# Score-bound reduction as one matmul, half-row output stores, and a simplified engine-order search in the attention and FFN layer kernel

A Trainium2 kernel in raw Bass for eight cores, reviewed for correctness before it was run.

## The reference

~~~python
import numpy as np
import jax
import jax.numpy as jnp
def _softmax(x, axis=-1):
    return jax.nn.softmax(x, axis=axis)
def _gelu(x):
    return jax.nn.gelu(x, approximate=True)
def _silu(x):
    return jax.nn.silu(x)
def _sigmoid(x):
    return jax.nn.sigmoid(x)
def _layernorm(x, axis=-1, eps=1e-5):
    m = jnp.mean(x, axis=axis, keepdims=True)
    v = jnp.var(x, axis=axis, keepdims=True)
    return (x - m) / jnp.sqrt(v + eps)
def _scatter_add(tgt, idx, src, axis=0):
    return tgt.at[idx].add(src)
def _segment_sum(src, seg, n):
    return jax.ops.segment_sum(src, seg, n)
kernel_name = 'mk_seq_preln_d1_jaxref_1024_8031fb'
def setup_inputs(seed: int = 0):
    np.random.seed(seed)
    _w = jnp.asarray
    def _L0_attn_setup():
        import jax, jax.numpy as jnp
        import numpy as np
        import math
        D_MODEL = 1024
        N_HEADS = 16
        DECAY_SCALE = 0.25
        def power_law_mask(n, decay_scale):
            i = jnp.arange(n)[:, None]
            j = jnp.arange(n)[None, :]
            delta = (i - j).astype(jnp.float32)
            decay = jnp.where(delta > 0, -decay_scale * jnp.log(jnp.maximum(delta, 1.0)), 0.0)
            return jnp.where(j > i, -jnp.inf, decay)
        key = jax.random.key(seed)
        ks = jax.random.split(key, 9)
        B, N, D = (2, 2048, D_MODEL)
        s = 1.0 / math.sqrt(D)
        return {'x': jax.random.normal(ks[0], (B, N, D), dtype=jnp.float32), 'Wq': jax.random.normal(ks[1], (D, D), dtype=jnp.float32) * s, 'bq': jnp.zeros((D,), dtype=jnp.float32), 'Wk': jax.random.normal(ks[2], (D, D), dtype=jnp.float32) * s, 'bk': jnp.zeros((D,), dtype=jnp.float32), 'Wv': jax.random.normal(ks[3], (D, D), dtype=jnp.float32) * s, 'bv': jnp.zeros((D,), dtype=jnp.float32), 'Wo': jax.random.normal(ks[4], (D, D), dtype=jnp.float32) * s, 'bo': jnp.zeros((D,), dtype=jnp.float32)}
    _L0_attn_in = _L0_attn_setup()
    def _L0_ffn_setup():
        import jax, jax.numpy as jnp
        import numpy as np
        OUT_FEATURES = 512
        IN_FEATURES = 512
        def _unfold_tt(G1, G2):
            W = jnp.einsum('abcd,cefg->abefdg', G1, G2)
            return W.reshape(OUT_FEATURES, IN_FEATURES)
        key = jax.random.key(seed)
        ks = jax.random.split(key, 5)
        std = np.sqrt(2.0 / IN_FEATURES).astype(np.float32)
        x = jax.random.normal(ks[0], (8, 4096, 2 * IN_FEATURES), dtype=jnp.float32)
        G1_R = jax.random.uniform(ks[1], (1, 32, 4, 32), jnp.float32, -std, std)
        G2_R = jax.random.uniform(ks[2], (4, 16, 1, 16), jnp.float32, -std, std)
        G1_I = jax.random.uniform(ks[3], (1, 32, 4, 32), jnp.float32, -std, std)
        G2_I = jax.random.uniform(ks[4], (4, 16, 1, 16), jnp.float32, -std, std)
        bias_real = jnp.zeros((OUT_FEATURES,), jnp.float32)
        bias_imag = jnp.zeros((OUT_FEATURES,), jnp.float32)
        return {'x': x, 'G1_R': G1_R, 'G2_R': G2_R, 'G1_I': G1_I, 'G2_I': G2_I, 'bias_real': bias_real, 'bias_imag': bias_imag}
    _L0_ffn_in = _L0_ffn_setup()
    _d = {
        "L0_attn_x": _L0_attn_in["x"],
        "L0_attn_Wq": _L0_attn_in["Wq"],
        "L0_attn_bq": _L0_attn_in["bq"],
        "L0_attn_Wk": _L0_attn_in["Wk"],
        "L0_attn_bk": _L0_attn_in["bk"],
        "L0_attn_Wv": _L0_attn_in["Wv"],
        "L0_attn_bv": _L0_attn_in["bv"],
        "L0_attn_Wo": _L0_attn_in["Wo"],
        "L0_attn_bo": _L0_attn_in["bo"],
        "L0_ffn_G1_R": _L0_ffn_in["G1_R"],
        "L0_ffn_G2_R": _L0_ffn_in["G2_R"],
        "L0_ffn_G1_I": _L0_ffn_in["G1_I"],
        "L0_ffn_G2_I": _L0_ffn_in["G2_I"],
        "L0_ffn_bias_real": _L0_ffn_in["bias_real"],
        "L0_ffn_bias_imag": _L0_ffn_in["bias_imag"],
    }
    _x0 = _d["L0_attn_x"]
    _d["L0_attn_x"] = jax.random.normal(jax.random.fold_in(jax.random.key(seed), 1), (8, 2048, 1024), dtype=_x0.dtype)
    del _x0
    return _d
def reference(L0_attn_x, L0_attn_Wq, L0_attn_bq, L0_attn_Wk, L0_attn_bk, L0_attn_Wv, L0_attn_bv, L0_attn_Wo, L0_attn_bo, L0_ffn_G1_R, L0_ffn_G2_R, L0_ffn_G1_I, L0_ffn_G2_I, L0_ffn_bias_real, L0_ffn_bias_imag):
    def _L0_attn_ref(x, Wq, bq, Wk, bk, Wv, bv, Wo, bo):
        import jax, jax.numpy as jnp
        import numpy as np
        import math
        D_MODEL = 1024
        N_HEADS = 16
        DECAY_SCALE = 0.25
        def power_law_mask(n, decay_scale):
            i = jnp.arange(n)[:, None]
            j = jnp.arange(n)[None, :]
            delta = (i - j).astype(jnp.float32)
            decay = jnp.where(delta > 0, -decay_scale * jnp.log(jnp.maximum(delta, 1.0)), 0.0)
            return jnp.where(j > i, -jnp.inf, decay)
        B, N, D = x.shape
        H = N_HEADS
        dk = D // H
        def proj(W, b):
            return (x @ W + b).reshape(B, N, H, dk).transpose(0, 2, 1, 3)
        Q, K, V = (proj(Wq, bq), proj(Wk, bk), proj(Wv, bv))
        scores = jnp.einsum('bhnd,bhmd->bhnm', Q, K) / jnp.sqrt(jnp.float32(dk))
        scores = scores + power_law_mask(N, DECAY_SCALE)[None, None]
        attn = jax.nn.softmax(scores, axis=-1)
        out = jnp.einsum('bhnm,bhmd->bhnd', attn, V)
        out = out.transpose(0, 2, 1, 3).reshape(B, N, D)
        return out @ Wo + bo
    def _L0_ffn_ref(x, G1_R, G2_R, G1_I, G2_I, bias_real, bias_imag):
        import jax, jax.numpy as jnp
        import numpy as np
        OUT_FEATURES = 512
        IN_FEATURES = 512
        def _unfold_tt(G1, G2):
            W = jnp.einsum('abcd,cefg->abefdg', G1, G2)
            return W.reshape(OUT_FEATURES, IN_FEATURES)
        W_real = _unfold_tt(G1_R, G2_R)
        W_imag = _unfold_tt(G1_I, G2_I)
        x_real, x_imag = jnp.split(x, 2, axis=-1)
        out_real = x_real @ W_real.T - x_imag @ W_imag.T + bias_real
        out_imag = x_real @ W_imag.T + x_imag @ W_real.T + bias_imag
        return jnp.concatenate([out_real, out_imag], axis=-1)
    x = L0_attn_x
    x = x + _L0_attn_ref(_layernorm(x, axis=-1), L0_attn_Wq, L0_attn_bq, L0_attn_Wk, L0_attn_bk, L0_attn_Wv, L0_attn_bv, L0_attn_Wo, L0_attn_bo)
    x = x + _L0_ffn_ref(_layernorm(x, axis=-1), L0_ffn_G1_R, L0_ffn_G2_R, L0_ffn_G1_I, L0_ffn_G2_I, L0_ffn_bias_real, L0_ffn_bias_imag)
    return x
~~~

## The kernel before

This version passed the check below.

Parts that the change does not touch are left out, as marked.

~~~python
import numpy as np
import ml_dtypes
import math
from contextlib import ExitStack
import concourse.bass as bass
import concourse.mybir as mybir
from concourse.bass_utils import run_bass_kernel_spmd
F32 = mybir.dt.float32
BF16 = mybir.dt.bfloat16
AF = mybir.ActivationFunctionType
ALU = mybir.AluOpType
AX = mybir.AxisListType
SEQ, D, H, DK = 2048, 1024, 16, 64
NT = SEQ // 128
FT = D // 128
PAIRS = FT
NCH = SEQ // 512
DEC_W = 2432
QR = 8
PR = 6
STEPS = [(c, p, mt) for c in range(NCH) for p in range(PAIRS) for mt in range(4 * c + 4)]
NSTEP = len(STEPS)
AHEAD, PATIENCE = 60, 0.3
ROUNDS, HOLD = 6, 0.15
EXP_FIXED = 300
def trim(c, mt):
    return max(0, 128 * mt - 512 * c)
def step_index(c, p, mt):
    return sum(PAIRS * (4 * cc + 4) for cc in range(c)) + p * (4 * c + 4) + mt
PASSES = {"T": FT, "K": FT, "Q": FT, "V": FT, "N": 4, "B": 4, "O": FT, "F": FT}
COST = {"T": 4.0, "K": 8.0, "Q": 8.0, "V": 8.0, "N": 2.0, "B": 1.0, "O": 8.0, "F": 8.0}
def first_half(c):
    t = 4 * c
    return [("K", c, 0), ("Q", c, 0), ("K", c, 1), ("Q", c, 1), ("K", c, 2), ("Q", c, 2), ("N", c, 0), ("K", c, 3),
            ("Q", c, 3), ("V", t, 0), ("N", c, 1), ("V", t + 1, 0), ("B", c, 0), ("V", t + 2, 0), ("V", t + 3, 0)]
def second_half(c):
    t = 4 * c
    out = [("K", c, 4), ("Q", c, 4), ("K", c, 5), ("Q", c, 5), ("K", c, 6), ("Q", c, 6), ("N", c, 2), ("K", c, 7),
           ("Q", c, 7)]
# ... lines 40 to 49 left out
def attention_fill():
# ... lines 51 to 62 left out
    return out + [(lab, NSTEP // 2) for lab in labels]
def pace(need, at):
    n = len(need) - 1
    goal, j = [0.0] * (n + 1), 0
# ... lines 67 to 72 left out
def make_fill():
# ... lines 74 to 99 left out
    queue, ended, acc, prev, lab, k = [lab for lab, _ in fill], {}, 0.0, [], None, 0
    def ready(lab, j):
        if lab[0] == "Q":
            of = (lab[1] * PAIRS + lab[2] - QR + 1) % (PAIRS * NCH)
# ... lines 104 to 151 left out
def make_orders(plan):
    pe, tasks = [], {}
    groups = [lab for s in plan for lab in s["done"]]
    last = {c * PAIRS + p: step_index(c, p, 4 * c + 3) for c in range(NCH) for p in range(PAIRS)}
    def task(engine, key, us, *of):
        tasks[key] = (engine, us, [k for k in of if k])
    def bank(u):
# ... lines 159 to 164 left out
    for k in pe:
# ... lines 166 to 168 left out
        elif k[0] == "V":
            c, p, mt = STEPS[k[1]]
            n = c * PAIRS + p
            task("pe", k, (512 - trim(c, mt)) / 1600 + 0.02, ("P", k[1]), mt == 0 and n and ("Z", n - 1),
                 ("E", ("V", mt, p // 4)))
        else:
            _, lab, k0, k1 = k
            what, n = lab[0], lab[1]
            of = {"T": [("A", n)], "K": [("E", ("T", 4 * n + j)) for j in range(4)], "V": [("E", ("T", n))],
                  "Q": [("E", ("T", 4 * n + 3))], "N": [("SQ", n, 2 * lab[-1]), ("SQ", n, 2 * lab[-1] + 1)],
                  "B": [("BL",) + lab[1:]], "O": [("Z", n // 4 * PAIRS + PAIRS - 1)], "F": [("E", ("T", NT + n)), n == 0 and ("WR", 7)]}[what]
            of += [("dma", "w" + what.lower() + "ab"[(lab[2] // 4 if what in "KQ" else lab[2])])] if (
                what in "KQ" and n == 0) or (what == "V" and n < 4) else []
            us = {"T": 0.06, "N": 0.08, "B": 0.14}.get(what, 0.216) * (k1 - k0)
            task("pe", k, us, *((of + [bank(groups.index(lab))]) if k0 == 0 else []))
            if k1 == PASSES[what]:
                task("end", ("D", lab), 0.0, k)
                more = []
                if what == "T" and n >= NT + 2:
                    more = [("D", ("F", n - NT - 2, 1))]
                elif what == "Q" and n:
                    more = [("S", last[(n - 1) * PAIRS + lab[2]])]
                elif what == "Q":
                    more = [("QB",)]
# ... lines 193 to 213 left out
    for n in range(2 * NT):
# ... lines 215 to 219 left out
        if n < NT:
# ... lines 221 to 223 left out
            task("dma", ("dma", "out", n), 4.0, ("E", ("F", n, 1)))
    pairs = [(c, p) for c in range(NCH) for p in range(PAIRS)]
    for i, (c, p) in enumerate(pairs):
        n = c * 4 + p // 2 - 2
        task("dve", ("SQ", c, p), 0.75, ("E", ("K", c, p)), ("E", ("Q", c, p)), i and ("SQ",) + pairs[i - 1],
             n >= 0 and ("D", ("N", n // 4, n % 4)))
    for c in range(NCH):
        for h in range(2):
            before = (c, 0) if h else (c - 1, 1) if c else None
            task("dve", ("BD", c, h), 0.15, ("E", ("N", c, 2 * h)), ("E", ("N", c, 2 * h + 1)), before and ("BL",) + before)
            task("act", ("BL", c, h), 0.3, ("BD", c, h), c and ("D", ("B", c - 1, h)))
            task("dve", ("BN", c, h), 0.15, ("E", ("B", c, h)), before and ("BN",) + before)
    task("dve", ("M", 0), 2.8, ("A", 3))
    task("act", ("M", 1), 2.4, ("M", 0))
    task("dve", ("M", 2), 1.5, ("M", 1))
    task("act", ("M", 3), 2.4, ("M", 2))
    task("dve", ("QB",), 0.1, ("A", 3))
    for i in range(56):
        task("dve", ("W", i), 0.6, ("W", i - 1) if i else ("dma", "g"), i >= 7 and i % 7 == 0 and ("WR", i // 7 - 1), i == 0 and ("M", 2))
        if i % 7 == 6:
            task("act", ("WR", i // 7), 1.4, ("W", i))
    for name, us in (("wka", 19.0), ("wqa", 26.0), ("wva", 34.0), ("wkb", 40.0), ("wqb", 47.0), ("wvb", 54.0), ("g", 62.0)):
        task("dma", ("dma", name), us)
    users = {k: [] for k in tasks}
    for k, (_, _, of) in tasks.items():
        for o in of:
            users[o].append(k)
    def latest(pe_at):
        late = {}
        for k in tasks:
            stack = [] if k in pe_at or k in late else [k]
            while stack:
                k = stack[-1]
                todo = [u for u in users[k] if u not in late and u not in pe_at]
                if todo:
                    stack += todo
                else:
                    late[k] = min([pe_at.get(u, late.get(u)) for u in users[k]] + [1e4]) - tasks[k][1] - 0.12
                    stack.pop()
        return late
    def run(late, seen):
        left = {k: len(of) for k, (_, _, of) in tasks.items()}
        ready = {k: 0.0 for k in tasks}
        could, coming, order = {}, {}, {}
        for e in ("act", "dve"):
            could[e], order[e] = [], []
            coming[e] = sorted((seen[k], k) for k in tasks if tasks[k][0] in (e, "any") and k in seen)
        begun, pe_at, mode = set(), {}, None
        heads = {what: [(i, k) for i, k in enumerate(pe) if k[0] == what][::-1] for what in "SVG"}
        free = {"pe": 0.0, "act": 0.0, "dve": 0.0}
        def length(k, engine):
            return tasks[k][1] + (0.4 if engine == "act" and k[0] == "E" and k[1][0] == "T" else 0.0)
        def finish(k, t):
            more = [(k, t)]
            while more:
                k, t = more.pop()
                for u in users[k]:
                    ready[u] = max(ready[u], t)
# ... lines 282 to 291 left out
        for k, (engine, us, of) in tasks.items():
            if not of:
                more = []
                arrive(k, more)
                for x, t in more:
                    finish(x, t)
        while any(heads.values()) or could["act"] or could["dve"]:
            starts = []
            first = min([q[-1][0] for q in heads.values() if q], default=0)
            for what, q in heads.items():
                if q and left[q[-1][1]] == 0 and q[-1][0] < first + AHEAD:
                    wait = PATIENCE if q[-1][0] > first else 0.0
                    starts.append((max(free["pe"] + wait, ready[q[-1][1]]), "pe" + what))
            for engine in could:
                if could[engine]:
                    starts.append((max(free[engine], min(ready[k] for k in could[engine])), engine))
            t, engine = min(starts)
            if engine[:2] == "pe":
                k = heads[engine[2]].pop()[1]
                t += 0.09 if k[0] != mode else 0.0
                mode, pe_at[k] = k[0], t
                free["pe"] = t + tasks[k][1]
                finish(k, free["pe"] + 0.17)
                continue
            k = min((k for k in could[engine] if ready[k] <= t), key=lambda k: (late[k], ready[k]))
            end = t + length(k, engine)
            soon = coming[engine]
            while soon and (soon[0][1] in begun or soon[0][0] <= t):
                soon.pop(0)
            hold = [at for at, u in soon[:12] if at < end - HOLD and u not in begun and late[u] < end
                    and late[u] < late[k]]
            if hold and late[k] > end + 1.0:
                free[engine] = hold[0]
                continue
            for e in could if tasks[k][0] == "any" else [engine]:
                could[e].remove(k)
            begun.add(k)
            order[engine].append(k)
            free[engine] = end
            finish(k, end + 0.12)
        assert len(begun) == sum(e in ("act", "dve", "any") for e, _, _ in tasks.values())
        return free["pe"], order, pe_at, ready
    best, pe_at, seen = None, {k: 0.6 * i for i, k in enumerate(pe)}, {}
    for _ in range(ROUNDS):
        end, order, pe_at, seen = run(latest(pe_at), seen)
        if best is None or end < best[0]:
            best = end, order, sorted(pe_at, key=pe_at.get)
    return best[1]["act"], best[1]["dve"], best[2]
PLAN = make_plan()
ACT_ORDER, DVE_ORDER, PE_ORDER = make_orders(PLAN)
GROUPS = [lab for s in PLAN for lab in s["done"]]
GROUP_AT = {lab: n for n, lab in enumerate(GROUPS)}
EVICT_AT = {}
for _order in (ACT_ORDER, DVE_ORDER):
    for _n, _w in enumerate([w for w in _order if w[0] == "E"]):
        EVICT_AT[_w[1]] = _n + 1
BY_ACT = {w[1] for w in ACT_ORDER if w[0] == "E"}
def build_program():
    nc = bass.Bass("TRN2", target_bir_lowering=False, dynamic_dma_scratch_size=8192)
    dx = nc.dram_tensor("x", [SEQ, D], F32, kind="ExternalInput").ap()
    dwq = nc.dram_tensor("wq", [2, 128, FT * 512], F32, kind="ExternalInput").ap()
    dwk = nc.dram_tensor("wk", [2, 128, FT * 512], F32, kind="ExternalInput").ap()
    dwv = nc.dram_tensor("wv", [2, 128, FT * 512], F32, kind="ExternalInput").ap()
    dwo = nc.dram_tensor("wo", [D, D], F32, kind="ExternalInput").ap()
    dcols = nc.dram_tensor("cols", [128, 20], F32, kind="ExternalInput").ap()
    dbv = nc.dram_tensor("bv", [1, D], F32, kind="ExternalInput").ap()
    dbo = nc.dram_tensor("bo", [1, D], F32, kind="ExternalInput").ap()
    dbf = nc.dram_tensor("bfn", [1, D], F32, kind="ExternalInput").ap()
    dg1 = nc.dram_tensor("g1t", [512, 256], F32, kind="ExternalInput").ap()
    dg2 = nc.dram_tensor("g2t", [512, 128], F32, kind="ExternalInput").ap()
    dident = nc.dram_tensor("ident", [128, 160], BF16, kind="ExternalInput").ap()
    dout = nc.dram_tensor("out", [SEQ, D], F32, kind="ExternalOutput").ap()
    with ExitStack() as TOP:
        E = TOP.enter_context
        def sem(name):
            return E(nc.semaphore(name))
# ... lines 368 to 370 left out
        s_xb = [sem(f"res_plus_bo{j}") for j in range(4)]
        s_fb = [sem(f"x2_plus_bf{j}") for j in range(4)]
        s_w = {n: sem(n) for n in ("wk_a", "wk_b", "wq_a", "wq_b", "wv_a", "wv_b", "wo_in")}
        s_ident, s_cols, s_g = sem("ident_in"), sem("cols_in"), sem("g_in")
        s_bv = [sem("bv_in_a"), sem("bv_in_b")]
        s_out = [sem("out_slot0"), sem("out_slot1")]
        s_const, s_grid, s_mmin, s_mask = sem("const_set"), sem("grid_set"), sem("mask_min"), sem("mask_step")
        s_mln, s_mdec = sem("mask_ln"), sem("mask_decay")
        s_bn, s_stat, s_rln, s_rstd, s_xn = (sem(n) for n in ("bn_part", "bn_set", "rstd_ln", "rstd_set", "xn_set"))
        s_grp, s_eva, s_evd = sem("group_done"), sem("evict_act"), sem("evict_dve")
        s_sq, s_bmax, s_bln, s_negc = (sem(n) for n in ("squared", "bound_max", "bound_ln", "negc_set"))
        s_st, s_exp, s_pm, s_av = (sem(n) for n in ("scores", "exp_done", "p_masked", "av_done"))
        s_rl, s_rc, s_attn = sem("den_ln"), sem("den_recip"), sem("attn_set")
        s_wf, s_wfr = sem("wf_step"), sem("wf_rounded")
        top = [nc.sbuf_base]
        def place(name, cols, dt, at=None, parts=128):
            size = cols * (4 if dt == F32 else 2)
            if at is None:
                at = (top[0] + 31) // 32 * 32
                top[0] = at + size
            return nc.alloc_sbuf_tensor_at(name, [parts, cols], dt, offset=at), at
        KT, _ = place("KT", PAIRS * SEQ, BF16)
# ... lines 393 to 398 left out
        QT, _ = place("QT", QR * 512, BF16)
        xnT, at_xnT = place("xnT", FT * 512, BF16)
        PT, _ = place("PT", PR * 1024, BF16)
        xrot, _ = place("xrot", 3 * 1024, F32)
        xnrot, _ = place("xnrot", 2 * 1024, BF16)
        recip, _ = place("recip", 256, F32)
        decay, _ = place("decay", DEC_W, BF16)
        ident, _ = place("ident_s", 160, BF16)
        ones32, _ = place("ones32", 32, BF16)
        cst, _ = place("cst", 4, F32)
        cols, _ = place("cols_s", 20, F32)
        bq8, _ = place("bq8_s", 8, F32)
        bvB, _ = place("bvB", 1024, F32)
        stat, _ = place("stat", 4 * 16, F32)
        nrm, _ = place("nrm", 16, F32)
        nrmx, _ = place("nrmx", 8, F32)
        bexp, _ = place("bexp", 16, F32)
        negc, _ = place("negc", 32, F32)
        assert top[0] <= nc.sbuf_usable_end
        B1, _ = place("B1", DEC_W, F32, at=at_v + 32768 - 8 * DEC_W)
        B2, _ = place("B2", DEC_W, F32, at=at_v + 32768 - 4 * DEC_W)
        wtmp, _ = place("wtmp", 512, F32, at=at_v + 32768 - 2048)
        xfirst, _ = place("xfirst", 4 * 1024, F32, at=at_attn)
        g1s, _ = place("g1s", 4 * 256, F32, at=at_attn + 16384)
        g2s, _ = place("g2s", 4 * 128, F32, at=at_attn + 16384 + 4096)
        wacc, _ = place("wacc", 512, F32, at=at_attn + 16384 + 6144)
        sqb, _ = place("sqb", 8 * 512, BF16, at=at_attn + 24576)
        Wo, _ = place("Wo", FT * D, BF16, at=at_wk)
# ... lines 427 to 430 left out
        stP = [E(nc.psum_tensor(f"stP{j}", [128, 1024], F32)) for j in range(2)]
        pv = E(nc.psum_tensor("pv", [128, 512], F32))
        pr = E(nc.psum_tensor("pr", [128, 512], F32))
        gp = [E(nc.psum_tensor(f"gp{j}", [128, 512], F32)) for j in range(2)]
        xnTv = xnT[:, :].rearrange("p (a n) -> p a n", a=FT)
        xn2Tv = xn2T[:, :].rearrange("p (s a n) -> p s a n", s=2, a=FT)
        def bank(lab):
            return gp[GROUP_AT[lab] % 2]
        def evicted(lab):
            return (s_eva if lab in BY_ACT else s_evd), EVICT_AT[lab]
        def x_tile(n):
# ... lines 442 to 464 left out
        def _(s):
# ... lines 466 to 472 left out
            load_x(3)
            s.dma_start(out=cols[:, :], in_=dcols).then_inc(s_cols, 16)
            for n in range(7, NT):
                s.wait_ge(s_xn, n - 2)
                load_x(n)
            for i in range(NT + 4):
                if i < NT:
                    if i < 3:
                        s.wait_ge(s_xn, NT - 2 + i)
                    elif i == 3:
                        s.wait_ge(s_grp, GROUP_AT[("Q", NCH - 1, PAIRS - 1)] + 1)
                    else:
                        s.wait_ge(*evicted(("O", i - 4, 1)))
                    s.dma_start(out=res_tile(i), in_=dx[i * 128:(i + 1) * 128, :]).then_inc(s_res[i % 4], 16)
                if i >= 4:
                    t = i - 4
                    s.wait_ge(*evicted(("F", t, 1)))
                    s.dma_start(out=dout[t * 128:(t + 1) * 128, :],
                                in_=outb[:, (t % 2) * 1024:(t % 2 + 1) * 1024]).then_inc(s_out[t % 2], 16)
            s.wait_ge(s_out[0], 16 * NT // 2)
            s.wait_ge(s_out[1], 16 * NT // 2)
        @blk.gpsimd
        def _(g):
            def weight(dst, src, half, got):
                g.dma_start(out=dst[:, half * 4096:(half + 1) * 4096], in_=src[half]).then_inc(got, 16)
            def load_bv(half):
                g.dma_start(out=bvB[:, half * 512:(half + 1) * 512],
                            in_=dbv[:, half * 512:(half + 1) * 512].partition_broadcast(128)).then_inc(s_bv[half], 16)
            def load_x(n):
                dst, got, _ = x_tile(n)
                g.dma_start(out=dst, in_=dx[n * 128:(n + 1) * 128, :]).then_inc(got, 16)
            g.iota(B1[:, :], [[1, DEC_W]], base=-384, channel_multiplier=-1,
                   allow_small_or_imprecise_dtypes=True).then_inc(s_grid, 1)
            g.wait_ge(s_x0[0], 16)
            weight(Wk, dwk, 0, s_w["wk_a"])
# ... lines 508 to 519 left out
            g.dma_start(out=g2s[:, :].rearrange("p (t n) -> p t n", t=4),
                        in_=dg2.rearrange("(t p) n -> p t n", p=128)).then_inc(s_g, 16)
            g.wait_ge(s_grp, GROUP_AT[("K", NCH - 1, PAIRS - 1)] + 1)
            g.dma_start(out=Wo[:, :].rearrange("p (t f) -> p t f", t=FT),
                        in_=dwo.rearrange("(t p) f -> p t f", p=128)).then_inc(s_w["wo_in"], 16)
# ... lines 525 to 539 left out
        def _(v):
            def norm_stats_first(n):
# ... lines 542 to 545 left out
                else:
                    src = x2_tile(n - NT)
                    v.wait_ge(*evicted(("O", n - NT, 0)))
                v.bn_stats(stat[:, o:o + 6], src[:, 0:512]).then_inc(s_bn, 1)
            def norm_stats_rest(n):
                o = (n % 4) * 16
                src = x_tile(n)[0] if n < NT else x2_tile(n - NT)
                if n >= NT:
                    v.wait_ge(*evicted(("O", n - NT, 1)))
                v.bn_stats(stat[:, o + 6:o + 12], src[:, 512:1024]).then_inc(s_bn, 1)
                v.wait_ge(s_bn, 2 * n + 2)
                v.bn_aggr(stat[:, o + 12:o + 14], stat[:, o:o + 12]).then_inc(s_stat, 1)
            def norm_apply(n):
# ... lines 559 to 561 left out
                if n >= 2:
                    v.wait_ge(s_grp, GROUP_AT[("T", n - 2)] + 1)
                v.tensor_scalar(xnrot[:, (n % 2) * 1024:(n % 2 + 1) * 1024], src, stat[:, o + 12:o + 13],
                                stat[:, o + 14:o + 15], ALU.subtract, ALU.mult).then_inc(s_xn, 1)
# ... lines 566 to 575 left out
            def evict(lab):
                what, ps = lab[0], bank(lab)
                v.wait_ge(s_grp, GROUP_AT[lab] + 1)
                if what == "T":
                    n = lab[1]
                    if n < NT:
                        dst = xnTv[:, :, (n % 4) * 128:(n % 4 + 1) * 128]
                    else:
                        if n >= NT + 2:
                            v.wait_ge(s_grp, GROUP_AT[("F", n - NT - 2, 1)] + 1)
                        dst = xn2Tv[:, n % 2]
                    v.tensor_copy(dst, ps[:, :].bitcast(BF16).rearrange("p (a n) -> p a n", a=FT)
# ... lines 588 to 598 left out
                elif what == "K":
                    c, p = lab[1], lab[2]
                    if c == 0:
                        v.wait_ge(s_cols, 16)
                    o = p * SEQ + c * 512
                    v.tensor_scalar_add(KT[:, o:o + 512], ps[:, :], cols[:, 8 + p:9 + p]).then_inc(s_evd, 1)
                elif what == "Q":
                    c, p = lab[1], lab[2]
# ... lines 607 to 613 left out
                elif what == "N":
                    c, u = lab[1], lab[2]
                    v.reduce_max(nrm[:, c * 4 + u:c * 4 + u + 1], ps[:, :], AX.X).then_inc(s_evd, 1)
                elif what == "O":
                    i, ch = lab[1], lab[2]
                    if ch == 0:
                        v.wait_ge(s_xb[i % 4], 16 * (i // 4 + 1))
                    v.tensor_add(x2_tile(i)[:, ch * 512:(ch + 1) * 512], ps[:, :],
                                 res_tile(i)[:, ch * 512:(ch + 1) * 512]).then_inc(s_evd, 1)
                elif what == "F":
                    i, ch = lab[1], lab[2]
                    if ch == 0:
                        v.wait_ge(s_fb[i % 4], 16 * (i // 4 + 1))
                        if i >= 2:
                            v.wait_ge(s_out[i % 2], 16 * (i // 2))
                    o = (i % 2) * 1024 + ch * 512
                    v.tensor_add(outb[:, o:o + 512], ps[:, :],
                                 x2_tile(i)[:, ch * 512:(ch + 1) * 512]).then_inc(s_evd, 1)
            def wf_step(n):
                u, k = divmod(n, 7)
                part, t = divmod(u, 4)
                acc3 = wacc[:, :].rearrange("p (b e) -> p b e", b=32)
                tmp3 = wtmp[:, :].rearrange("p (b e) -> p b e", b=32)
                if n == 0:
# ... lines 638 to 644 left out
                if k == 0 or k % 2 == 1:
                    o1 = t * 256 + part * 128 + r * 32
                    o2 = t * 128 + part * 64 + r * 16
                    v.tensor_mul(acc3 if k == 0 else tmp3,
                                 g1s[:, o1:o1 + 32].unsqueeze(2).to_broadcast([128, 32, 16]),
                                 g2s[:, o2:o2 + 16].unsqueeze(1).to_broadcast([128, 32, 16])).then_inc(s_wf, 1)
                else:
                    v.tensor_add(wacc[:, :], wacc[:, :], wtmp[:, :]).then_inc(s_wf, 1)
            def square(c, p):
                n = c * 4 + p // 2
                if n >= 2:
                    v.wait_ge(s_grp, GROUP_AT[("N", (n - 2) // 4, (n - 2) % 4)] + 1)
                v.wait_ge(*evicted(("K", c, p)))
                v.wait_ge(*evicted(("Q", c, p)))
                sq, o = squares(n), (p % 2) * 1024
                qs = q_slot(c, p)
                ks = p * SEQ + c * 512
                v.tensor_mul(sq[:, o:o + 512], QT[:, qs:qs + 512], QT[:, qs:qs + 512]).then_inc(s_sq, 1)
                v.tensor_mul(sq[:, o + 512:o + 1024], KT[:, ks:ks + 512], KT[:, ks:ks + 512]).then_inc(s_sq, 1)
            def bound_max(c, h):
                v.wait_ge(*evicted(("N", c, 2 * h + 1)))
                if c >= 1:
                    v.wait_ge(s_bln, 2 * c - 1 + h)
                v.tensor_reduce(nrmx[:, 2 * h:2 * h + 2],
                                nrm[:, 0:4 * (c + 1)].rearrange("r (c p) -> r p c", p=4)[:, 2 * h:2 * h + 2],
                                AX.X, ALU.max).then_inc(s_bmax, 1)
            def bound_neg(c, h):
                v.wait_ge(*evicted(("B", c, h)))
                to = negc[:, c * 8:(c + 1) * 8].rearrange("r (e u) -> r e u", e=2)[:, :, 2 * h:2 * h + 2]
                of = bexp[:, h * 8:(h + 1) * 8].rearrange("r (k u) -> r k u", u=2)
                v.scalar_tensor_tensor(to, of[:, 0:2], -1.0, of[:, 2:4], ALU.mult, ALU.subtract).then_inc(s_negc, 1)
            def mask_mult(g):
                c, p, mt = STEPS[g]
                no = trim(c, mt)
                off = 384 + c * 512 - mt * 128
                if g == 0:
# ... lines 681 to 685 left out
            def normalise(n):
                if n == 2 * PAIRS:
                    v.wait_ge(s_wfr, 16)
                if n in (3 * PAIRS, 3 * PAIRS + 4):
                    v.wait_ge(s_grp, GROUP_AT[("N", NCH - 1, 2 + (n - 3 * PAIRS) // 4)] + 1)
                v.wait_ge(s_rc, n + 1)
                to = 64 * (n % 2)
                for a in range(2):
# ... lines 694 to 696 left out
                    ins = v.tensor_mul(out, pv[x:x + 64, :].rearrange("p (d m q) -> p d m q", d=2, q=64),
                                       recip[x:x + 64, :].rearrange("p (m q) -> p m q", q=64).unsqueeze(1)
                                       .to_broadcast([64, 2, 4, 64]))
                ins.then_inc(s_attn, 1)
            v.memset(cst[:, 0:1], 1e-5).then_inc(s_const, 1)
            v.memset(cst[:, 1:2], math.log(0.5)).then_inc(s_const, 1)
            v.memset(cst[:, 2:3], 1e-18).then_inc(s_const, 1)
            v.memset(ones32[:, :], 1.0).then_inc(s_const, 1)
            for what, *n in DVE_ORDER:
# ... lines 706 to 716 left out
                    norm_apply(*n)
                elif what == "SQ":
                    square(*n)
                elif what == "M":
                    mask(*n)
                elif what == "W":
                    wf_step(*n)
                elif what == "BD":
                    bound_max(*n)
                elif what == "BN":
                    bound_neg(*n)
                elif what == "QB":
                    v.wait_ge(s_cols, 16)
                    v.tensor_scalar_mul(bq8[:, :], cols[:, 0:8], 0.125).then_inc(s_const, 1)
        @blk.scalar
        def _(a):
            def norm_rstd(n):
                o = (n % 4) * 16
                a.wait_ge(s_stat, n + 1)
# ... lines 736 to 749 left out
            def evict(lab):
                what, ps = lab[0], bank(lab)
                a.wait_ge(s_grp, GROUP_AT[lab] + 1)
                if what == "K":
                    c, p = lab[1], lab[2]
                    if c == 0:
                        a.wait_ge(s_cols, 16)
                    o = p * SEQ + c * 512
                    a.activation(KT[:, o:o + 512], ps[:, :], AF.Identity, bias=cols[:, 8 + p:9 + p]).then_inc(s_eva, 1)
                elif what == "Q":
                    c, p = lab[1], lab[2]
# ... lines 761 to 767 left out
                elif what == "B":
                    c, h = lab[1], lab[2]
                    if c >= 1:
                        a.wait_ge(s_negc, 2 * c - 1 + h)
                    a.activation(bexp[:, h * 8:(h + 1) * 8], ps[:, 0:8], AF.Exp, bias=cst[:, 1:2],
                                 scale=0.5).then_inc(s_eva, 1)
                elif what == "T":
# ... lines 775 to 777 left out
                    else:
                        if n >= NT + 2:
                            a.wait_ge(s_grp, GROUP_AT[("F", n - NT - 2, 1)] + 1)
                        dst = xn2Tv[:, n % 2]
                    a.activation(dst, ps[:, :].bitcast(BF16).rearrange("p (a n) -> p a n", a=FT),
                                 AF.Copy).then_inc(s_eva, 1)
            def wf_round(u):
# ... lines 785 to 789 left out
                a.activation(Wf[:, o:o + 512], wacc[:, :], AF.Copy, scale=-1.0 if part else 1.0).then_inc(s_wfr, 1)
            def bound_ln(c, h):
                a.wait_ge(s_bmax, 2 * c + h + 1)
                if c >= 1:
                    a.wait_ge(s_grp, GROUP_AT[("B", c - 1, h)] + 1)
                a.activation(nrmx[:, 4 + 2 * h:6 + 2 * h], nrmx[:, 2 * h:2 * h + 2], AF.Ln,
                             bias=cst[:, 2:3]).then_inc(s_bln, 1)
            def exp(g):
                c, p, mt = STEPS[g]
                no = trim(c, mt)
                if p % 4 == 0 and mt == 0:
                    a.wait_ge(s_negc, 2 * c + p // 4 + 1)
                a.wait_ge(s_st, g + 1)
                if g >= PR:
# ... lines 804 to 832 left out
        def _(t):
            def group(lab, k0, k1):
                what, ps, u = lab[0], bank(lab), GROUP_AT[lab]
                if k0 == 0 and u >= 2:
                    t.wait_ge(*evicted(GROUPS[u - 2]))
                if what == "T":
                    n = lab[1]
# ... lines 840 to 847 left out
                elif what in ("K", "Q"):
                    c, p = lab[1], lab[2]
                    if k0 == 0 and what == "K" and p == 0:
                        t.wait_ge(*evicted(("T", 4 * c + 3)))
                    if k0 == 0 and c == 0:
                        piece = {0: "_a", 4: "_b"}.get(p)
                        if piece:
                            t.wait_ge(s_w["w" + what.lower() + piece], 16)
                    W = Wk if what == "K" else Wq
# ... lines 857 to 860 left out
                elif what == "V":
                    i, half = lab[1], lab[2]
                    if k0 == 0:
                        t.wait_ge(*evicted(("T", i)))
                        if i == 0:
                            t.wait_ge(s_w["wv_" + "ab"[half]], 16)
# ... lines 867 to 871 left out
                elif what == "N":
                    n = lab[1] * 4 + lab[2]
                    if k0 == 0:
                        t.wait_ge(s_sq, 4 * n + 4)
                        if n == 0:
                            t.wait_ge(s_ident, 16)
                    sq = squares(n)
                    for k in range(k0, k1):
                        ins = t.matmul(ps[32 * k:32 * k + 32, :], ident[:, 128:160], sq[:, k * 512:(k + 1) * 512],
                                       start=True, stop=True, tile_position=(0, 32 * k), skip_group_check=True)
                elif what == "B":
                    if k0 == 0:
                        t.wait_ge(s_bln, 2 * lab[1] + lab[2] + 1)
                        if lab[1:] == (0, 0):
                            t.wait_ge(s_cols, 16)
                    for k in range(k0, k1):
                        ins = t.matmul(ps[:, 2 * k:2 * k + 2], cols[:, 16 + k:17 + k].to_broadcast([128, 128]),
                                       nrmx[:, 4 + 2 * lab[2]:6 + 2 * lab[2]],
                                       start=True, stop=True, skip_group_check=True)
                elif what == "O":
                    i, ch = lab[1], lab[2]
                    if k0 == 0 and ch == 0 and i % 4 == 0:
                        t.wait_ge(s_attn, PAIRS * (i // 4 + 1))
                        if i == 0:
                            t.wait_ge(s_w["wo_in"], 16)
                    o = (i // 4) * PAIRS * 512 + (i % 4) * 128
                    for k in range(k0, k1):
                        ins = t.matmul(ps[:, :], attnT[:, o + k * 512:o + k * 512 + 128],
                                       Wo[:, k * D + ch * 512:k * D + (ch + 1) * 512],
                                       start=(k == 0), stop=(k == FT - 1))
                elif what == "F":
                    i, ch = lab[1], lab[2]
                    if k0 == 0 and ch == 0:
                        t.wait_ge(*evicted(("T", NT + i)))
                        if i == 0:
                            t.wait_ge(s_wfr, 16)
# ... lines 908 to 910 left out
                if k1 == PASSES[what]:
                    ins.then_inc(s_grp, 1)
            def scores(g):
                c, p, mt = STEPS[g]
                no = trim(c, mt)
                if mt == 0:
                    t.wait_ge(*evicted(("K", c, p)))
                    t.wait_ge(*evicted(("Q", c, p)))
                if g >= 2:
                    t.wait_ge(s_exp, g - 1)
# ... lines 921 to 924 left out
                t.matmul(stP[g % 2][:, 512 + no:1024], KT[64:128, ks:ks + 128], QT[64:128, qs + no:qs + 512],
                         start=True, stop=True, tile_position=(64, 0)).then_inc(s_st, 1)
            def attn_v(g):
                c, p, mt = STEPS[g]
# ... lines 929 to 938 left out
                if p % 4 == 0 and mt >= 4 * c:
                    t.wait_ge(*evicted(("V", mt, p // 4)))
                groups = [(a, h) for a in range(2) for h in range(2)]
                for half in range(2):
# ... lines 943 to 948 left out
                for a, h in groups:
                    x = 32 * (2 * a + h)
                    ins = t.matmul(pr[x:x + 32, no // 2:256], ones32[:, :], p_part(g, h, a, no),
                                   start=first, stop=last, tile_position=(0, x), skip_group_check=True)
                ins.then_inc(s_av, 1)
            for what, *n in PE_ORDER:
                if what == "S":
# ... lines 956 to 961 left out
_NC_CACHE = {}
# ... lines 963 to 966 left out
def kernel(L0_attn_x, L0_attn_Wq, L0_attn_bq, L0_attn_Wk, L0_attn_bk,
# ... lines 968 to 982 left out
    def rows1(G):
        X = np.asarray(G, dtype=np.float32)[0].transpose(2, 1, 0)
        return np.broadcast_to(X[:, None], (32, 16, 4, 32)).reshape(512, 128)
    def rows2(G):
        Y = np.asarray(G, dtype=np.float32)[:, :, 0, :].transpose(2, 0, 1)
        return np.broadcast_to(Y[None], (32, 16, 4, 16)).reshape(512, 64)
    g1t = np.ascontiguousarray(np.concatenate([rows1(L0_ffn_G1_R), rows1(L0_ffn_G1_I)], axis=1))
    g2t = np.ascontiguousarray(np.concatenate([rows2(L0_ffn_G2_R), rows2(L0_ffn_G2_I)], axis=1))
    ident = np.zeros((128, 160), dtype=ml_dtypes.bfloat16)
    ident[:, 0:128] = np.eye(128, dtype=ml_dtypes.bfloat16)
    ident[0:64, 128] = 1
    ident[64:128, 129] = 1
    cols = np.zeros((128, 20), dtype=np.float32)
    cols[:, 0:8] = bq.reshape(8, 128).T
    cols[:, 8:16] = bk.reshape(8, 128).T
    for h in range(2):
        for par in range(2):
            cols[64 * par + h, 16 + h * 2 + par] = 1
            cols[64 * par + 32 + h, 16 + h * 2 + par] = 1
    wq, wk, wv = (np.ascontiguousarray(w.reshape(FT, 128, 2, 512).transpose(2, 1, 0, 3).reshape(2, 128, FT * 512))
                  for w in (wq, wk, wv))
    wo = np.ascontiguousarray(wo.reshape(4, 2, 2, 2, 32, D).transpose(0, 3, 1, 2, 4, 5).reshape(D, D))
    nc = _get_program()
    shared = {"wq": wq, "wk": wk, "wv": wv, "wo": wo, "cols": cols,
# ... lines 1007 to 1012 left out
~~~

## The change

The per-chunk score bound used four small fp32 matmuls against selector columns. The new version multiplies the logs by the selectors on VectorE into `lsel`, then sums over partitions with a single matmul against a column of ones. Each finished output tile is now stored as two 512-column halves, so the first store starts as soon as its half is evicted. The offline order search drops the hold heuristic, tries several patience values, and models PE tiling switches and early transposes more closely.

~~~diff
--- before.py
+++ after.py
@@ -19,16 +19,17 @@
 QR = 8
 PR = 6
 STEPS = [(c, p, mt) for c in range(NCH) for p in range(PAIRS) for mt in range(4 * c + 4)]
 NSTEP = len(STEPS)
-AHEAD, PATIENCE = 60, 0.3
-ROUNDS, HOLD = 6, 0.15
+AHEAD = 60
+PATIENCE = (0.1, 0.15, 0.2, 0.3)
+ROUNDS = 4
 EXP_FIXED = 300
 def trim(c, mt):
     return max(0, 128 * mt - 512 * c)
 def step_index(c, p, mt):
     return sum(PAIRS * (4 * cc + 4) for cc in range(c)) + p * (4 * c + 4) + mt
-PASSES = {"T": FT, "K": FT, "Q": FT, "V": FT, "N": 4, "B": 4, "O": FT, "F": FT}
+PASSES = {"T": FT, "K": FT, "Q": FT, "V": FT, "N": 4, "B": 1, "O": FT, "F": FT}
 COST = {"T": 4.0, "K": 8.0, "Q": 8.0, "V": 8.0, "N": 2.0, "B": 1.0, "O": 8.0, "F": 8.0}
 def first_half(c):
     t = 4 * c
     return [("K", c, 0), ("Q", c, 0), ("K", c, 1), ("Q", c, 1), ("K", c, 2), ("Q", c, 2), ("N", c, 0), ("K", c, 3),
@@ -175,12 +176,12 @@
             _, lab, k0, k1 = k
             what, n = lab[0], lab[1]
             of = {"T": [("A", n)], "K": [("E", ("T", 4 * n + j)) for j in range(4)], "V": [("E", ("T", n))],
                   "Q": [("E", ("T", 4 * n + 3))], "N": [("SQ", n, 2 * lab[-1]), ("SQ", n, 2 * lab[-1] + 1)],
-                  "B": [("BL",) + lab[1:]], "O": [("Z", n // 4 * PAIRS + PAIRS - 1)], "F": [("E", ("T", NT + n)), n == 0 and ("WR", 7)]}[what]
+                  "B": [("BM",) + lab[1:]], "O": [("Z", n // 4 * PAIRS + PAIRS - 1)], "F": [("E", ("T", NT + n)), n == 0 and ("WR", 7)]}[what]
             of += [("dma", "w" + what.lower() + "ab"[(lab[2] // 4 if what in "KQ" else lab[2])])] if (
                 what in "KQ" and n == 0) or (what == "V" and n < 4) else []
-            us = {"T": 0.06, "N": 0.08, "B": 0.14}.get(what, 0.216) * (k1 - k0)
+            us = {"T": 0.12 if what == "T" and n < 4 else 0.06, "N": 0.08, "B": 0.3}.get(what, 0.216) * (k1 - k0)
             task("pe", k, us, *((of + [bank(groups.index(lab))]) if k0 == 0 else []))
             if k1 == PASSES[what]:
                 task("end", ("D", lab), 0.0, k)
                 more = []
@@ -231,8 +232,9 @@
         for h in range(2):
             before = (c, 0) if h else (c - 1, 1) if c else None
             task("dve", ("BD", c, h), 0.15, ("E", ("N", c, 2 * h)), ("E", ("N", c, 2 * h + 1)), before and ("BL",) + before)
             task("act", ("BL", c, h), 0.3, ("BD", c, h), c and ("D", ("B", c - 1, h)))
+            task("dve", ("BM", c, h), 0.12, ("BL", c, h), before and ("BM",) + before, c and ("D", ("B", c - 1, h)))
             task("dve", ("BN", c, h), 0.15, ("E", ("B", c, h)), before and ("BN",) + before)
     task("dve", ("M", 0), 2.8, ("A", 3))
     task("act", ("M", 1), 2.4, ("M", 0))
     task("dve", ("M", 2), 1.5, ("M", 1))
@@ -260,15 +262,14 @@
                 else:
                     late[k] = min([pe_at.get(u, late.get(u)) for u in users[k]] + [1e4]) - tasks[k][1] - 0.12
                     stack.pop()
         return late
-    def run(late, seen):
+    def run(late, patience):
         left = {k: len(of) for k, (_, _, of) in tasks.items()}
         ready = {k: 0.0 for k in tasks}
-        could, coming, order = {}, {}, {}
+        could, order = {}, {}
         for e in ("act", "dve"):
             could[e], order[e] = [], []
-            coming[e] = sorted((seen[k], k) for k in tasks if tasks[k][0] in (e, "any") and k in seen)
         begun, pe_at, mode = set(), {}, None
         heads = {what: [(i, k) for i, k in enumerate(pe) if k[0] == what][::-1] for what in "SVG"}
         free = {"pe": 0.0, "act": 0.0, "dve": 0.0}
         def length(k, engine):
@@ -299,44 +300,39 @@
             starts = []
             first = min([q[-1][0] for q in heads.values() if q], default=0)
             for what, q in heads.items():
                 if q and left[q[-1][1]] == 0 and q[-1][0] < first + AHEAD:
-                    wait = PATIENCE if q[-1][0] > first else 0.0
+                    wait = patience if q[-1][0] > first else 0.0
                     starts.append((max(free["pe"] + wait, ready[q[-1][1]]), "pe" + what))
             for engine in could:
                 if could[engine]:
                     starts.append((max(free[engine], min(ready[k] for k in could[engine])), engine))
             t, engine = min(starts)
             if engine[:2] == "pe":
                 k = heads[engine[2]].pop()[1]
-                t += 0.09 if k[0] != mode else 0.0
-                mode, pe_at[k] = k[0], t
+                tiling = "V" if k[0] == "G" and k[1][0] == "N" else k[0]
+                t += 0.09 if tiling != mode else 0.0
+                mode, pe_at[k] = tiling, t
                 free["pe"] = t + tasks[k][1]
                 finish(k, free["pe"] + 0.17)
                 continue
             k = min((k for k in could[engine] if ready[k] <= t), key=lambda k: (late[k], ready[k]))
             end = t + length(k, engine)
-            soon = coming[engine]
-            while soon and (soon[0][1] in begun or soon[0][0] <= t):
-                soon.pop(0)
-            hold = [at for at, u in soon[:12] if at < end - HOLD and u not in begun and late[u] < end
-                    and late[u] < late[k]]
-            if hold and late[k] > end + 1.0:
-                free[engine] = hold[0]
-                continue
             for e in could if tasks[k][0] == "any" else [engine]:
                 could[e].remove(k)
             begun.add(k)
             order[engine].append(k)
             free[engine] = end
             finish(k, end + 0.12)
         assert len(begun) == sum(e in ("act", "dve", "any") for e, _, _ in tasks.values())
-        return free["pe"], order, pe_at, ready
-    best, pe_at, seen = None, {k: 0.6 * i for i, k in enumerate(pe)}, {}
-    for _ in range(ROUNDS):
-        end, order, pe_at, seen = run(latest(pe_at), seen)
-        if best is None or end < best[0]:
-            best = end, order, sorted(pe_at, key=pe_at.get)
+        return free["pe"], order, pe_at
+    best = None
+    for patience in PATIENCE:
+        pe_at = {k: 0.45 * i for i, k in enumerate(pe)}
+        for _ in range(ROUNDS):
+            end, order, pe_at = run(latest(pe_at), patience)
+            if best is None or end < best[0]:
+                best = end, order, sorted(pe_at, key=pe_at.get)
     return best[1]["act"], best[1]["dve"], best[2]
 PLAN = make_plan()
 ACT_ORDER, DVE_ORDER, PE_ORDER = make_orders(PLAN)
 GROUPS = [lab for s in PLAN for lab in s["done"]]
@@ -352,9 +348,9 @@
     dwq = nc.dram_tensor("wq", [2, 128, FT * 512], F32, kind="ExternalInput").ap()
     dwk = nc.dram_tensor("wk", [2, 128, FT * 512], F32, kind="ExternalInput").ap()
     dwv = nc.dram_tensor("wv", [2, 128, FT * 512], F32, kind="ExternalInput").ap()
     dwo = nc.dram_tensor("wo", [D, D], F32, kind="ExternalInput").ap()
-    dcols = nc.dram_tensor("cols", [128, 20], F32, kind="ExternalInput").ap()
+    dcols = nc.dram_tensor("cols", [128, 21], F32, kind="ExternalInput").ap()
     dbv = nc.dram_tensor("bv", [1, D], F32, kind="ExternalInput").ap()
     dbo = nc.dram_tensor("bo", [1, D], F32, kind="ExternalInput").ap()
     dbf = nc.dram_tensor("bfn", [1, D], F32, kind="ExternalInput").ap()
     dg1 = nc.dram_tensor("g1t", [512, 256], F32, kind="ExternalInput").ap()
@@ -377,9 +373,9 @@
         s_const, s_grid, s_mmin, s_mask = sem("const_set"), sem("grid_set"), sem("mask_min"), sem("mask_step")
         s_mln, s_mdec = sem("mask_ln"), sem("mask_decay")
         s_bn, s_stat, s_rln, s_rstd, s_xn = (sem(n) for n in ("bn_part", "bn_set", "rstd_ln", "rstd_set", "xn_set"))
         s_grp, s_eva, s_evd = sem("group_done"), sem("evict_act"), sem("evict_dve")
-        s_sq, s_bmax, s_bln, s_negc = (sem(n) for n in ("squared", "bound_max", "bound_ln", "negc_set"))
+        s_sq, s_bmax, s_bln, s_bsel, s_negc = (sem(n) for n in ("squared", "bound_max", "bound_ln", "bound_sel", "negc_set"))
         s_st, s_exp, s_pm, s_av = (sem(n) for n in ("scores", "exp_done", "p_masked", "av_done"))
         s_rl, s_rc, s_attn = sem("den_ln"), sem("den_recip"), sem("attn_set")
         s_wf, s_wfr = sem("wf_step"), sem("wf_rounded")
         top = [nc.sbuf_base]
@@ -405,14 +401,15 @@
         decay, _ = place("decay", DEC_W, BF16)
         ident, _ = place("ident_s", 160, BF16)
         ones32, _ = place("ones32", 32, BF16)
         cst, _ = place("cst", 4, F32)
-        cols, _ = place("cols_s", 20, F32)
+        cols, _ = place("cols_s", 21, F32)
         bq8, _ = place("bq8_s", 8, F32)
         bvB, _ = place("bvB", 1024, F32)
         stat, _ = place("stat", 4 * 16, F32)
         nrm, _ = place("nrm", 16, F32)
         nrmx, _ = place("nrmx", 8, F32)
+        lsel, _ = place("lsel", 16, F32)
         bexp, _ = place("bexp", 16, F32)
         negc, _ = place("negc", 32, F32)
         assert top[0] <= nc.sbuf_usable_end
         B1, _ = place("B1", DEC_W, F32, at=at_v + 32768 - 8 * DEC_W)
@@ -485,13 +482,15 @@
                         s.wait_ge(*evicted(("O", i - 4, 1)))
                     s.dma_start(out=res_tile(i), in_=dx[i * 128:(i + 1) * 128, :]).then_inc(s_res[i % 4], 16)
                 if i >= 4:
                     t = i - 4
-                    s.wait_ge(*evicted(("F", t, 1)))
-                    s.dma_start(out=dout[t * 128:(t + 1) * 128, :],
-                                in_=outb[:, (t % 2) * 1024:(t % 2 + 1) * 1024]).then_inc(s_out[t % 2], 16)
-            s.wait_ge(s_out[0], 16 * NT // 2)
-            s.wait_ge(s_out[1], 16 * NT // 2)
+                    for ch in range(2):
+                        s.wait_ge(*evicted(("F", t, ch)))
+                        o = (t % 2) * 1024 + ch * 512
+                        s.dma_start(out=dout[t * 128:(t + 1) * 128, ch * 512:(ch + 1) * 512],
+                                    in_=outb[:, o:o + 512]).then_inc(s_out[t % 2], 16)
+            s.wait_ge(s_out[0], 16 * NT)
+            s.wait_ge(s_out[1], 16 * NT)
         @blk.gpsimd
         def _(g):
             def weight(dst, src, half, got):
                 g.dma_start(out=dst[:, half * 4096:(half + 1) * 4096], in_=src[half]).then_inc(got, 16)
@@ -624,9 +623,9 @@
                     i, ch = lab[1], lab[2]
                     if ch == 0:
                         v.wait_ge(s_fb[i % 4], 16 * (i // 4 + 1))
                         if i >= 2:
-                            v.wait_ge(s_out[i % 2], 16 * (i // 2))
+                            v.wait_ge(s_out[i % 2], 32 * (i // 2))
                     o = (i % 2) * 1024 + ch * 512
                     v.tensor_add(outb[:, o:o + 512], ps[:, :],
                                  x2_tile(i)[:, ch * 512:(ch + 1) * 512]).then_inc(s_evd, 1)
             def wf_step(n):
@@ -667,8 +666,17 @@
                     v.wait_ge(s_bln, 2 * c - 1 + h)
                 v.tensor_reduce(nrmx[:, 2 * h:2 * h + 2],
                                 nrm[:, 0:4 * (c + 1)].rearrange("r (c p) -> r p c", p=4)[:, 2 * h:2 * h + 2],
                                 AX.X, ALU.max).then_inc(s_bmax, 1)
+            def bound_select(c, h):
+                v.wait_ge(s_bln, 2 * c + h + 1)
+                if c >= 1:
+                    v.wait_ge(s_grp, GROUP_AT[("B", c - 1, h)] + 1)
+                else:
+                    v.wait_ge(s_cols, 16)
+                v.tensor_mul(lsel[:, 8 * h:8 * h + 8].rearrange("r (k u) -> r k u", u=2),
+                             cols[:, 16:20].unsqueeze(2).to_broadcast([128, 4, 2]),
+                             nrmx[:, 4 + 2 * h:6 + 2 * h].unsqueeze(1).to_broadcast([128, 4, 2])).then_inc(s_bsel, 1)
             def bound_neg(c, h):
                 v.wait_ge(*evicted(("B", c, h)))
                 to = negc[:, c * 8:(c + 1) * 8].rearrange("r (e u) -> r e u", e=2)[:, :, 2 * h:2 * h + 2]
                 of = bexp[:, h * 8:(h + 1) * 8].rearrange("r (k u) -> r k u", u=2)
@@ -722,8 +730,10 @@
                 elif what == "W":
                     wf_step(*n)
                 elif what == "BD":
                     bound_max(*n)
+                elif what == "BM":
+                    bound_select(*n)
                 elif what == "BN":
                     bound_neg(*n)
                 elif what == "QB":
                     v.wait_ge(s_cols, 16)
@@ -880,15 +890,11 @@
                         ins = t.matmul(ps[32 * k:32 * k + 32, :], ident[:, 128:160], sq[:, k * 512:(k + 1) * 512],
                                        start=True, stop=True, tile_position=(0, 32 * k), skip_group_check=True)
                 elif what == "B":
                     if k0 == 0:
-                        t.wait_ge(s_bln, 2 * lab[1] + lab[2] + 1)
-                        if lab[1:] == (0, 0):
-                            t.wait_ge(s_cols, 16)
-                    for k in range(k0, k1):
-                        ins = t.matmul(ps[:, 2 * k:2 * k + 2], cols[:, 16 + k:17 + k].to_broadcast([128, 128]),
-                                       nrmx[:, 4 + 2 * lab[2]:6 + 2 * lab[2]],
-                                       start=True, stop=True, skip_group_check=True)
+                        t.wait_ge(s_bsel, 2 * lab[1] + lab[2] + 1)
+                    ins = t.matmul(ps[:, 0:8], cols[:, 20:21].to_broadcast([128, 128]),
+                                   lsel[:, 8 * lab[2]:8 * lab[2] + 8], start=True, stop=True)
                 elif what == "O":
                     i, ch = lab[1], lab[2]
                     if k0 == 0 and ch == 0 and i % 4 == 0:
                         t.wait_ge(s_attn, PAIRS * (i // 4 + 1))
@@ -991,9 +997,10 @@
     ident = np.zeros((128, 160), dtype=ml_dtypes.bfloat16)
     ident[:, 0:128] = np.eye(128, dtype=ml_dtypes.bfloat16)
     ident[0:64, 128] = 1
     ident[64:128, 129] = 1
-    cols = np.zeros((128, 20), dtype=np.float32)
+    cols = np.zeros((128, 21), dtype=np.float32)
+    cols[:, 20] = 1
     cols[:, 0:8] = bq.reshape(8, 128).T
     cols[:, 8:16] = bk.reshape(8, 128).T
     for h in range(2):
         for par in range(2):
~~~

## The check

The check is the build for the chip, then a run in the instruction-level simulator with its race detector on. The run must end, and the outputs must be finite and agree with the reference within bounds. The ways it can end:

A. it passes
B. a data race: two accesses to the same memory (SBUF, PSUM or DRAM) that nothing orders, a PSUM bank conflict among them
C. a semaphore race: a wait that different increments can meet, or an increment or clear that is not ordered with a wait and can change what the wait sees
D. deadlock or hang: instructions wait on each other for ever, whether the build finds the cycle, the simulator stops, or the run times out
E. NaN or inf turns up in an output or on the way
F. wrong values: finite, but they differ from the reference by more than the check allows
G. a read of memory that was never written or still holds another tile's data, or an access out of bounds
H. the build refuses the kernel: no space, an operand or instruction that the hardware rules do not allow, or a check of the builder such as low-precision accumulation
I. the chip stops the program with an error

## The review, before the run

**Bound chain, data.** The old result was `ps[:, 2k+u] = sum_p cols[p,16+k] * nrmx[p,4+2h+u]`. The new code forms `lsel[p, 8h+2k+u]` as that product and sums it with `cols[:, 20:21]`. The host sets that column with `cols[:, 20] = 1`. The values and column order match what `bound_neg` reads from `bexp`. All 8 columns of a half of `lsel` are written (4 x 2). `nrmx` holds finite logs on all 128 partitions, since the N group writes four 32-row blocks and Ln adds 1e-18. The zero selectors therefore multiply finite numbers. Both VectorE inputs start at partition 0. The broadcast views follow the form already used in `wf_step`, and the stride-0 stationary operand existed before.

**Bound chain, ordering.**
- ACT Ln to VectorE: `v.wait_ge(s_bln, 2 * c + h + 1)`. The BL tasks run in (c, h) order because each BD depends on the preceding BL.
- VectorE to PE: `t.wait_ge(s_bsel, 2 * lab[1] + lab[2] + 1)`. There is one increment per (c, h), serialised by the `("BM",) + before` dependency.
- Reuse of `lsel` half h: `bound_select` waits for group B(c-1, h).
- Reuse of `nrmx[:, 4+2h:6+2h]`: its reader is now VectorE, yet `bound_ln` still waits on `s_grp` of B(c-1, h). That matmul waited for `s_bsel`, so the earlier select has finished. The order is transitive and holds.
- `cols` on PE: the direct `s_cols` wait is gone. `bound_select` with c = 0 waits for it before incrementing `s_bsel`, so PE inherits the order.
- The bank still waits for `evicted(GROUPS[u - 2])`. A single `start=True, stop=True` matmul into columns 0:8 leaves no open group, so dropping `skip_group_check` is sound.

**PASSES["B"] = 1.** The group body no longer loops over k. With k0 = 0 and k1 = 1 it issues one matmul and one `s_grp` increment.

**Output stores.** NT = 16 gives 8 tiles per slot, two stores each, 16 per store: 8 x 2 x 16 = 256 = `16 * NT`. Before F(i, 0) is evicted, the slot's semaphore can hold at most 32 x (i // 2). The next stores on that slot wait for F(i, 0), which follows this wait. So `v.wait_ge(s_out[i % 2], 32 * (i // 2))` needs every increment issued so far, and two stores in flight on one semaphore cannot satisfy it early. A half-0 store overlaps only the half-1 write, on disjoint columns. The sync queue now waits for F(t, 0) and then F(t, 1), so no new cycle appears.

F(i, 1) has no slot wait of its own and relies on F(i, 0) coming first in the VectorE order. Bank reuse makes PE wait for the eviction two groups back, and F(i, 0) is ready about 1.7 us earlier (8 x 0.216). Among the F(i, 0), only F(15, 0) lacks a later bank user, and it has a later deadline than F(15, 1). By then the engine has nothing else queued.

**Space.** `cols` grows from 80 to 84 bytes inside the same 96-byte step, and `lsel` adds 64 bytes per partition. Taking the six hidden placements as V, attnT and four 16 KiB weights, the total is about 220,032 bytes. The limit is 221,184 (224 KiB minus the 8 KiB scratch), so this fits unless the base offset is large.

**Order search.** The removed names `seen`, `coming` and `HOLD` have no use left in the visible code. Every candidate order comes from a run that honours the task graph. The new BM task carries the same dependencies as the waits in `bound_select`, except the one for `cols`. `k[1][0]` is evaluated only for G entries.

**Least trust.** The regenerated ACT, VectorE and PE orders deserve the least trust. They are sure not to deadlock if each real wait has a matching task dependency or waits on work that does not depend on the ordered engines, and if the fixed orders of the sync and gpsimd queues, where a wait holds everything behind it, are covered by task dependencies too. Examples are the `s_wfr` and N waits in `normalise` and the `s_negc` wait in the B eviction, whose tasks are partly out of view. A missing edge that the old order happened to respect could deadlock. The B eviction is covered in practice, because BN(c-1, h) gates the exps of chunk c-1. The other waits predate this change.

A 85%, B 3%, C 2%, D 5%, E 0.5%, F 1.5%, G 0.5%, H 2%, I 0.5%

Forecast: A

## The result

The version passed the check. It also gave the right result on a Trainium2 chip.

## Why

**Bound arithmetic.** The old four matmuls summed `cols[p,16+k] * nrmx[p,...]` over partitions. The new code multiplies first, in `bound_select`, and sums with `cols[:, 20:21].to_broadcast([128, 128])`, which the host fills with `cols[:, 20] = 1`. The selectors are 0 or 1, so the product changes no selected value. The result keeps column 2k+u, which `bound_neg` reads as `"r (k u) -> r k u"`. Zero selectors are harmless only because every log is finite: the N group writes all four 32-row blocks, and the Ln adds the 1e-18 held in `cst[:, 2:3]`. A missing ones column would have made every sum zero, and a swapped `(u k)` view would have mixed the bounds.

**New stage in the chain.** ACT increments `s_bln`, VectorE waits for `2 * c + h + 1` and increments `s_bsel`, and PE waits for the same count of `s_bsel`. A count names the right half only if the selects are issued in (c, h) order. The edge `before and ("BM",) + before` forces that. The dispatch branch `elif what == "BM":` with its call `bound_select(*n)` is just as necessary. Without it the task would pass through the loop unissued, and PE would wait on `s_bsel` for ever.

**Reuse in the chain.** `lsel` half h is rewritten only after `GROUP_AT[("B", c - 1, h)] + 1`, so its matmul has finished. The logs in `nrmx` are now read by VectorE, while the reuse wait in `bound_ln` is still the one for that B group. This is enough because the group itself waited for the select. The B group on PE no longer waits on `s_cols`. For c = 0 `bound_select` takes that wait, and PE inherits the order through `s_bsel`.

**PSUM.** One matmul with `start=True, stop=True` writes columns 0:8 and closes its group at once. The bank is still protected by `t.wait_ge(*evicted(GROUPS[u - 2]))`. The new `PASSES["B"]` of 1 agrees with a body that no longer loops, so the group gives one `s_grp` increment.

**Half-row stores.** Each slot serves 8 tiles with two stores each, so its semaphore ends at 8 x 2 x 16 = 256, which is `16 * NT`. Before tile i reuses a slot, VectorE waits for `32 * (i // 2)`. That is every increment the slot can have received, because the next store there follows the eviction that is waiting. For i = 2 the value is 32, both halves of tile 0.

Keeping the old `16 * (i // 2)` would have let 16 increments at i = 2, perhaps drawn from both halves, release a buffer still being read. The Trainium skill's page "DMA: Bandwidth & Descriptors" describes this hazard for two transfers on one semaphore. The old final wait of 128 would likewise have let the kernel end before its last stores landed.

**Order search.** The candidate orders come from a list run that starts a task only when its dependencies are done. The BM task carries the same predecessors as the waits in `bound_select`, except the one for `cols`, which a DMA on another queue supplies. Dropping the hold heuristic removes choices, not dependencies.

**Not settled.** The generated ACT, VectorE and PE orders are not printed, and no run with a part left out is shown. That F(i, 0) precedes F(i, 1) on VectorE rests on the scheduler's modelled ready times and deadlines, not on a printed wait. The SBUF total rests on the build having accepted it. Whether the change is faster is not shown.

## On a chip

On a chip the DMA engines finish independently, so a wait for a partial count on a semaphore shared by two stores could be met in different interleavings; the Trainium skill's page "DMA: Bandwidth & Descriptors" states that the engines finish independently and that one transfer's increments can fill another's count. Here the waits on `s_out` demand every increment issued so far, and the run on a Trainium2 chip gave the right result. That run is no proof for every timing.

## The review in hindsight

The forecast was right. The deciding step was the store count: "So `v.wait_ge(s_out[i % 2], 32 * (i // 2))` needs every increment issued so far", which closes the most likely new race with numbers. The second was the transitive argument that `bound_ln` may keep its old wait on the B group, since "That matmul waited for `s_bsel`, so the earlier select has finished."

One step is softer than the rest. That F(i, 0) is evicted before F(i, 1) was argued from modelled durations and bank reuse, and no printed line enforces it. The emitted order, which is not printed, would be the direct evidence. The same reliance existed before the change, since the slot wait already stood only under `if ch == 0`. The review named the regenerated orders as the least trusted place, which was fair: they are what the printed code pins down least.

## What to carry to other kernels

When one transfer is split in two on the same semaphore, recompute every wait on it, the reuse wait and the final one alike, and check that each asks for all increments that can have been issued by then. When a stage is put between a producer and a consumer, list the old waits that were moved or kept, and show that each still covers the new reader through the chain. When an instruction order is generated, check that each new wait has a matching edge in the task graph, or waits on work that does not depend on the ordered engines, and that each new task has a branch in the dispatch.
